# A change to a kernel

A Trainium2 kernel in raw Bass. Each change is traced through the code before it is run; then its result is given, and at the end why.

## The inputs

From the reference program:

~~~python
kernel_name = 'mk_xattn_ffn_d1_seqx_r4_282c24'
~~~

The reference program's inputs, by name, type and shape:

~~~text
x: float32 [32, 256, 256]
ctx_1024: float32 [32, 120, 256]
L0_xattn_Wq: float32 [256, 256]
L0_xattn_Wk: float32 [256, 256]
L0_xattn_Wv: float32 [256, 256]
L0_xattn_Wp: float32 [256, 256]
L0_xattn_bp: float32 [256]
L0_ffn_norm_weight: float32 [256]
L0_ffn_router_weight: float32 [16, 256]
L0_ffn_router_bias: float32 [16]
L0_ffn_fc1_weight: float32 [16, 1024, 256]
L0_ffn_fc1_bias: float32 [16, 1024]
L0_ffn_fc2_weight: float32 [16, 256, 1024]
L0_ffn_fc2_bias: float32 [16, 256]
~~~

## The kernel

This version passes the check below. Parts that the changes do not touch are left out, as marked.

~~~python
import concourse.bass as bass
from concourse import mybir
from contextlib import ExitStack
FP32 = mybir.dt.float32
FP32R = mybir.dt.float32r
BF16 = mybir.dt.bfloat16
FP16 = mybir.dt.float16
I32 = mybir.dt.int32
U32 = mybir.dt.uint32
ALU = mybir.AluOpType
ACT = mybir.ActivationFunctionType
AX = mybir.AxisListType
P = 128
B, S, D = 32, 256, 256
M = 120
H, DH = 16, 16
KD = D // P
TB = S // P
N = B * S
NT = N // P
E = 16
F = 1024
KF = F // P
CAP = N // E
NC = 8
CT = N // NC
TC = NT // NC
GT = CAP // P
GROUPS = ((0, 2), (2, 4), (4, 8), (8, 12), (12, 16))
SA, SB = 32, 16
EPS = 1e-5
SCALE = DH ** -0.5
HP = P // 2
HN, HALVES, HE = 4, 2, 2
MAX_ROW = 3
NQ = TB * HN
NCONST = 7
GMAX = float(CAP) - 0.5
ROUNDS = 8
CLOCK = (24, 8)
ALONE = 2
HT = CT // 2
SMAX = GMAX - NC * HT / 2
# ... lines 44 to 49 stand in the diff
    halves = [XG[u][:, :, :].rearrange("p g d -> p (g d)")[:, HT * v:HT * (v + 1)] for u in range(2) for v in range(2)]
    return logits, columns, halves[0], halves[1], halves[2:4]
def attention_phase(nc, ctx, sem, bank, ident, L, search_tiles, search_consts, x, ctxT, wq, wk, wv, wp, bp, nw, rw, rb, out, xn_table):
    def sb(name, shape, dt):
        return ctx.enter_context(nc.sbuf_tensor(name, shape, dt))
    def pair(name, shape, dt):
        return [sb(f"{name}{u}", shape, dt) for u in range(2)]
    wq_sb, wk_sb, wv_sb, wp_sb = (sb(n, [P, KD, D], FP32) for n in ("wq_sb", "wk_sb", "wv_sb", "wp_sb"))
    bp_sb = sb("bp_sb", [P, D], FP32)
    nw_sb = sb("nw_sb", [P, KD], FP32)
    rw_sb = sb("rw_sb", [P, KD, E], FP32)
    rb_sb = sb("rb_sb", [P, E], FP32)
    minus_half = sb("minus_half", [P, TB], FP32)
    warm = sb("warm", [P, 1], FP32)
    no_max = sb("no_max", [H, S], FP32)
    ones = sb("ones", [HALVES, H * M], FP32)
    X = pair("X", [P, TB, D], FP32)
    XB = pair("XB", [P, TB, D], FP32)
    CTX = pair("CTX", [P, KD, M], FP32)
    bn1, mv1, rstd1 = pair("bn1", [P, TB, 6], FP32), pair("mv1", [P, TB, 2], FP32), pair("rstd1", [P, TB], FP32)
    ve1 = pair("ve1", [P, TB], FP32)
    XN = pair("XN", [P, TB, D], FP32)
    XNT = pair("XNT", [P, KD, S], FP32)
    QH, QL = sb("QH", [P, HE, S], FP32R), sb("QL", [P, HE, S], FP32R)
    KH, KL = sb("KH", [P, HALVES, HE, M], FP32R), sb("KL", [P, HALVES, HE, M], FP32R)
    QX = pair("QX", [P, HN * HE, S], FP32R)
    KX = pair("KX", [P, HN, HALVES, HE, M], FP32R)
    VA = pair("VA", [P, H, DH, 2], FP32)
    NM = pair("NM", [P, TB, H], FP32)
    NMT = sb("NMT", [H, S], FP32R)
    PT = pair("PT", [P, H, S], FP32)
    PVS = sb("PVS", [P, 2, 2 * S], FP32)
    OC, RC, RR = (sb(n, [P, KD, S], FP32) for n in ("OC", "RC", "RR"))
    OT = pair("OT", [P, KD, S], FP32)
    X1 = pair("X1", [P, TB, D], FP32)
    bn2, mv2, rstd2 = pair("bn2", [P, TB, 6], FP32), pair("mv2", [P, TB, 2], FP32), pair("rstd2", [P, TB], FP32)
    ve2 = pair("ve2", [P, TB], FP32)
    XN2 = pair("XN2", [P, TB, D], FP32)
    XN2T = pair("XN2T", [P, KD, S], FP32)
    LT, LPF, odd, _, (not_sign, even) = search_views(search_tiles)
    LP, mx = LPF.rearrange("p (j q) -> p j q", j=TC), search_tiles[3]
    EARLY = TC - TB
    smax_bank = bank[0:2]
    logits_t = bank[0:2]
    def score_bank(b, n):
        return bank[0:2] if known(b) and b == B - 1 and n % 2 else bank[2:4]
    pv_bank = [bank[4], bank[6]]
    value_bank, proj_bank = bank[4], bank[4]
    xn_bank, max_bank, logit_bank = bank[5], bank[5], bank[5]
    key_bank = bank[6]
    query_bank, xn2_bank = bank[7], bank[7]
    wk_loaded, w_loaded = sem("wk_loaded"), sem("w_loaded")
    x_loaded = [sem(f"x_loaded{u}") for u in range(2)]
    ctx_loaded = [sem(f"ctx_loaded{u}") for u in range(2)]
    x1_stored = [sem(f"x1_stored{u}") for u in range(2)]
    xn2_stored = [sem(f"xn2_stored{u}") for u in range(2)]
    qx_moved = [sem(f"qx_moved{u}") for u in range(2)]
    kx_moved = [sem(f"kx_moved{u}") for u in range(2)]
    max_moved = [sem(f"max_moved{u}") for u in range(2)]
    ones_moved = sem("ones_moved")
    oc_moved, rc_moved = sem("oc_moved"), sem("rc_moved")
    pool_const, dve_const, search_const = sem("pool_const"), sem("dve_const"), sem("search_const")
    stats1_a, stats1_ready = sem("stats1_a"), sem("stats1_ready")
    ve1_ready, rstd1_ready = sem("ve1_ready"), sem("rstd1_ready")
    xn_ready, xb_ready = sem("xn_ready"), sem("xb_ready")
    xnT_done, xnT_ready = sem("xnT_done"), sem("xnT_ready")
    q_done, qh_ready, ql_ready = sem("q_done"), sem("qh_ready"), sem("ql_ready")
    k_done, kh_ready, kl_ready = sem("k_done"), sem("kh_ready"), sem("kl_ready")
    v_done, va_ready = sem("v_done"), sem("va_ready")
    smax_done, max_ready = sem("smax_done"), sem("max_ready")
    nmT_done, nmT_ready = sem("nmT_done"), sem("nmT_ready")
    score_done, exp_ready = sem("score_done"), sem("exp_ready")
    pv_done, pvs0_ready, pvs1_ready = sem("pv_done"), sem("pvs0_ready"), sem("pvs1_ready")
    rr_ready, oT_ready = sem("rr_ready"), sem("oT_ready")
    proj_done, x1_ready = sem("proj_done"), sem("x1_ready")
    stats2_a, stats2_ready = sem("stats2_a"), sem("stats2_ready")
    ve2_ready, rstd2_ready = sem("ve2_ready"), sem("rstd2_ready")
    xn2_ready = sem("xn2_ready")
    xn2T_done, xn2T_ready = sem("xn2T_done"), sem("xn2T_ready")
    logit_done, logit_ready = sem("logit_done"), sem("logit_ready")
# ... lines 130 to 545 left out
    def _(pe):
        pe.wait_ge(pool_const, 2)
        pe.wait_ge(wk_loaded, 16)
        def step(i, c):
# ... lines 550 to 692 left out
            def keep_clock(times):
                for _ in range(times):
                    pe.matmul(bank[3][:, 0:HALVES * M], QX[0][:, 0, 0:P], KX[0][:, 0, :, 0, :], start=True, stop=True)
# ... lines 696 to 710 left out
            if last == 3:
                keep_clock(CLOCK[1])
# ... lines 713 to 729 left out
            if last == 1:
                keep_clock(CLOCK[0])
# ... lines 732 to 766 left out
def routed_phase(nc, ctx, sem, bank, ident, L, search_tiles, search_consts, slot_table, first_ranks, xn_table, w1T, b1, w2T, b2, nw, out):
# ... lines 768 to 775 left out
    W1, W2 = sb("W1", [P, KD, F], FP32), sb("W2", [P, KF, D], FP32)
    W1H, W1L = sb("W1H", [P, KD, F], FP32R), sb("W1L", [P, KD, F], FP32R)
    W2H, W2L = sb("W2H", [P, KF, D], FP32R), sb("W2L", [P, KF, D], FP32R)
    B1, NW = sb("B1", [P, E * KF], FP32), sb("NW", [P, KD], FP32)
# ... lines 780 to 791 left out
    before = sb("before", [P, GT, P], FP16)
# ... lines 793 to 802 left out
    HH, HL = pair("HH", [P, KF, CAP], FP32R), pair("HL", [P, KF, CAP], FP32R)
# ... lines 804 to 806 left out
    cand, missed, both = (sb(n, [P, 1], U32) for n in ("cand", "missed", "both"))
# ... lines 808 to 848 left out
    w1_loaded, w2_loaded, c_loaded = sem("w1_loaded"), sem("w2_loaded"), sem("c_loaded")
    w1h_ready, w1l_ready, w2h_ready, w2l_ready = (sem(n) for n in ("w1h_ready", "w1l_ready", "w2h_ready", "w2l_ready"))
    b2_loaded = [sem(f"b2_loaded{u}") for u in range(2)]
    gathered = [sem(f"gathered{u}") for u in range(2)]
    first_ranked = [sem(f"first_ranked{u}") for u in range(2)]
    first_gated = [sem(f"first_gated{u}") for u in range(2)]
    ranked = [sem(f"ranked{u}") for u in range(2)]
    rank_consts, spread_ready, ends_done, ends_ready = (sem(n) for n in ("rank_consts", "spread_ready", "ends_done", "ends_ready"))
# ... lines 857 to 862 left out
    h_done, hf_ready, hh_ready, hl_ready = sem("h_done"), sem("hf_ready"), sem("hh_ready"), sem("hl_ready")
# ... lines 864 to 869 left out
    def _(sp):
# ... lines 871 to 884 left out
        sp.dma_start(NW[:, :], nw).then_inc(c_loaded, 16)
        sp.dma_start(B1[:, :], b1).then_inc(c_loaded, 16)
# ... lines 887 to 895 left out
        rows = table_rows.rearrange("p j s q -> p (j s q)")
        for e in (2, 0, 1, 3):
            sp.dma_start(slot_table.rearrange("(e c j) w -> e c (j w)", e=E, c=NC)[e], rows[e:P:E, :]).then_inc(early_stored, 16)
        for c in range(NC):
            sp.dma_start(slot_table.rearrange("(e c j) w -> c e (j w)", e=E, c=NC)[c, 4:E, :], rows[E * c + 4:E * (c + 1), :]) \
                .then_inc(slot_stored, 16)
        sp.wait_ge(early_stored, 64)
        sp.wait_ge(slot_stored, 16 * NC)
        sp.wait_ge(gathered[1], 16 * GT)
        load_1(2)
        with sp.Fori(1, E // 2 - 1) as i:
            for u in range(2):
                load_1(2 * i + (u + 1))
                load_2(2 * i + u)
                load_b(2 * i + u, u)
        load_1(E - 1)
        load_2(E - 2)
        load_b(E - 2, 0)
        load_2(E - 1)
        load_b(E - 1, 1)
    @block.gpsimd
    def _(pool):
        def lookup(dst, table, rows, done, gs=range(GT)):
            for g in gs:
                pool.indirect_dma_start(out=dst[:, g, :], out_offset=None, in_=table,
                                        in_offset=bass.IndirectOffsetOnAxis(ap=rows[:, g:g + 1], axis=0)).then_inc(done, 16)
        def ranks(i, u):
            e = 2 * i + u
            pool.wait_ge(ri_ready, e - 1)
            pool.sem_inc(pool_passed, 1)
            lookup(RK[u], slot_table, RI[u], ranked[u])
        def gather(i, u):
            e = 2 * i + u
            pool.wait_ge(idx_ready, e + 1)
            pool.wait_ge(xt_done, e - 1)
            pool.sem_inc(pool_passed, 1)
            lookup(XG[u], xn_table, II[u], gathered[u])
        def add_up(i, u, first):
            e = 2 * i + u
            pool.wait_ge(c_ready, e + 1)
            if not first:
                pool.wait_ge(added, 16 * GT * e)
            pool.sem_inc(pool_passed, 1)
            for g in range(GT):
                pool.indirect_dma_start(out=out, in_=C[u][:, g, :], in_offset=None, compute_op=ALU.add,
                                        out_offset=bass.IndirectOffsetOnAxis(ap=IO[u][:, g:g + 1], axis=0)) \
                    .then_inc(added, 16)
        pool.tensor_scalar(minus_half_e[:, :], same_e16[:, :], -0.5, 0.0, ALU.mult, ALU.add).then_inc(weights_ready, 1)
        pool.iota(s_col[:, :], pattern=[[1, GT]], base=0, channel_multiplier=GT,
                  allow_small_or_imprecise_dtypes=True).then_inc(rank_consts, 1)
        pool.iota(first_row[:, :, :], pattern=[[0, 1], [NT, E]], base=0, channel_multiplier=0,
                  allow_small_or_imprecise_dtypes=True).then_inc(rank_consts, 1)
        pool.iota(p_row[:, :], pattern=[[1, P]], base=0, channel_multiplier=0,
                  allow_small_or_imprecise_dtypes=True).then_inc(rank_consts, 1)
        pool.memset(row_of[:, E:E + 2, :], 0).then_inc(rank_consts, 1)
        pool.memset(ones16[:, :], 1.0).then_inc(rank_consts, 1)
        pool.tensor_tensor(expl, L[:, :, :], mx[:, :, :].to_broadcast([P, NT, E]), ALU.subtract).then_inc(lx_ready, 1)
        pool.wait_ge(ex_ready, 1)
        sum_experts(pool, tree, expl, sum_ready)
        pool.wait_ge(w1h_ready, 2)
        pool.tensor_tensor(W1L[:, :, :], W1[:, :, :], W1H[:, :, :].bitcast(FP32), ALU.subtract).then_inc(w1l_ready, 2)
        pool.wait_ge(w2h_ready, 1)
        pool.tensor_tensor(W2L[:, :, :], W2[:, :, :], W2H[:, :, :].bitcast(FP32), ALU.subtract).then_inc(w2l_ready, 1)
        pool.wait_ge(w1h_ready, 4)
        for k in range(KD):
            pool.tensor_tensor(W1_1[:, 1, k, :, :], W1[:, k, :].rearrange("p (f c) -> p f c", c=P),
                               W1_1[:, 0, k, :, :].bitcast(FP32), ALU.subtract).then_inc(w1l_ready, 1)
        pool.wait_ge(first_stored, 16 * FE)
        pool.wait_ge(row_ready, 1)
        def landed(done, count):
            pool.wait_ge(done, 16 * GT * count)
        lookup(FR[0], first_ranks, row_of[:, 0, :], first_ranked[0])
        lookup(FR[1], first_ranks, row_of[:, 1, :], first_ranked[1], range(GT // 2))
        pool.wait_ge(idx_ready, 1)
        lookup(XG[0], xn_table, II[0], gathered[0])
        lookup(FR[1], first_ranks, row_of[:, 1, :], first_ranked[1], range(GT // 2, GT))
        pool.wait_ge(idx_ready, 2)
        lookup(XG[1], xn_table, II[1], gathered[1])
        pool.wait_ge(early_stored, 64)
        pool.wait_ge(probs_ready, 1)
# ... lines 976 to 993 stand in the diff
        gather(2, 0)
        landed(gathered[0], 3)
        ranks(3, 0)
        add_up(0, 1, False)
        landed(added, 2)
        gather(2, 1)
        with pool.Fori(2, E // 2 - 2) as i:
            ranks(i + 1, 1)
            add_up(i - 1, 0, False)
            gather(i + 1, 0)
            ranks(i + 2, 0)
            add_up(i - 1, 1, False)
            gather(i + 1, 1)
        ranks(E // 2 - 1, 1)
        add_up(E // 2 - 3, 0, False)
        gather(E // 2 - 1, 0)
        add_up(E // 2 - 3, 1, False)
        gather(E // 2 - 1, 1)
        add_up(E // 2 - 2, 0, False)
        add_up(E // 2 - 2, 1, False)
        add_up(E // 2 - 1, 0, False)
        for g in range(GT):
            pool.wait_ge(last_c, g + 1)
            if g == 0:
                pool.wait_ge(added, 16 * GT * (E - 1))
            pool.indirect_dma_start(out=out, in_=C[1][:, g, :], in_offset=None, compute_op=ALU.add,
                                    out_offset=bass.IndirectOffsetOnAxis(ap=IO[1][:, g:g + 1], axis=0)).then_inc(added, 16)
        pool.wait_ge(added, 16 * GT * E)
    @block.vector
    def _(dve):
        n = [0]
        def then(ins):
            n[0] += 1
            ins.then_inc(step_dve, 1)
            dve.wait_ge(step_dve, n[0])
        def decide(turn, r, alone=False):
            m = 3 * ROUNDS * turn + (BASE + 3 * r)
            own = slice(0 if alone else HT, CT)
            dve.tensor_scalar(junk[:, own], LT[:, own], cand[:, :].bitcast(FP32), None, ALU.is_ge, ALU.add,
                              accum_out=count16[:, :]).then_inc(count_ready, 1)
            dve.tensor_scalar(bit[(r + 1) % 2][:, :], bit[r % 2][:, :], 1, None, ALU.logical_shift_right) \
                .then_inc(bit_ready, 1)
            dve.wait_ge(bit_ready, ROUNDS * turn + (r + 2))
            dve.tensor_scalar(both[:, :], cand[:, :], bit[(r + 1) % 2][:, :], None, ALU.bitwise_xor).then_inc(step_dve, 1)
            dve.wait_ge(total_done, ROUNDS * turn + (r + 2))
            dve.tensor_scalar(missed[:, :], cnt_bank[:, 0:1], GMAX if alone else SMAX, bit[r % 2][:, :], ALU.is_lt, ALU.mult) \
                .then_inc(step_dve, 1)
            dve.wait_ge(step_dve, m + 2)
            dve.tensor_scalar(cand[:, :], both[:, :], missed[:, :], None, ALU.bitwise_xor).then_inc(step_dve, 1)
            dve.wait_ge(step_dve, m + 3)
        dve.tensor_scalar(junk, LT, 0.0, None, ALU.is_ge, ALU.add, accum_out=count16[:, :]).then_inc(count_ready, 1)
        dve.memset(bit[0][:, :], 1 << 30).then_inc(bit_ready, 1)
        dve.wait_ge(total_done, 1)
        then(dve.tensor_scalar(missed_i[:, :], cnt_bank[:, 0:1], GMAX, None, ALU.is_lt))
        then(dve.tensor_scalar(cand_i[:, :], missed_i[:, :], 31, 31, ALU.logical_shift_left, ALU.arith_shift_right))
        dve.wait_ge(bit_ready, 1)
        then(dve.tensor_scalar(cand[:, :], cand_i[:, :].bitcast(U32), bit[0][:, :], None, ALU.bitwise_xor))
        assert n[0] == BASE
        for r in range(30 % ROUNDS):
            decide(0, r, r < ALONE)
        with dve.Fori(0, 30 // ROUNDS) as turn:
            for r in range(30 % ROUNDS, 30 % ROUNDS + ROUNDS):
                decide(turn, r)
        decide(0, 30, True)
        n[0] = BASE + 3 * 31
        thr = cand[:, :].bitcast(FP32)
        dve.tensor_scalar(gt, LT, thr, None, ALU.is_gt, ALU.add, accum_out=counts[:, 0:1]).then_inc(step_dve, 1)
        dve.tensor_scalar(eq, LT, thr, None, ALU.is_equal, ALU.add, accum_out=counts[:, 1:2]).then_inc(step_dve, 1)
        n[0] += 2
        dve.wait_ge(step_dve, n[0])
        dve.sem_inc(count_ready, 1)
        then(dve.tensor_tensor_scan(gt_count, gt, zero_row[:, :], zero_row[:, 0:1], ALU.add, ALU.add))
        dve.wait_ge(total_done, 33)
        then(dve.tensor_copy(need[:, 0:4], cnt_bank[:, 0:4]))
        dve.tensor_scalar(need[:, 4:5], need[:, 2:3], need[:, 0:1], float(CAP), ALU.subtract, ALU.add).then_inc(need_ready, 1)
        dve.tensor_tensor(need[:, 5:6], need[:, 2:3], need[:, 3:4], ALU.add).then_inc(need_ready, 1)
        dve.wait_ge(need_ready, 2)
        then(dve.tensor_tensor_scan(eq_count, eq, zero_row[:, :], need[:, 5:6], ALU.add, ALU.add))
        dve.scalar_tensor_tensor(prefix, eq_count, need[:, 4:5], gt_count, ALU.min, ALU.add).then_inc(prefix_ready, 1)
        def spread_of(lo, hi):
# ... lines 1074 to 1133 left out
        def find_first(u):
            dve.wait_ge(first_ranked[u], 16 * GT)
            count(u, FR, first_place, range(GT))
            dve.wait_ge(place_ready, u + 1)
            numbers(u, u, first_place)
        def pick_first(u):
            dve.wait_ge(first_gated[u], 16 * GT)
            pick(u, u, first_rows[u], first_place)
        def find(i, u, r):
            if r == 0:
                dve.wait_ge(ranked[u], 16 * GT * i)
                dve.sem_inc(dve_passed, 1)
            count(u, RK, place, (r,))
            if r == GT - 1:
                dve.wait_ge(gathered[u], 16 * GT * i)
                dve.wait_ge(place_ready, 2 * i + u + 1)
                numbers(2 * i + u, u, place)
        def find_gates(i, u):
            e = 2 * i + u
            dve.wait_ge(ranked[u], 16 * GT * i)
            dve.sem_inc(dve_passed, 1)
            pick(e, u, RK[u], place)
            if not isinstance(e, int) or e + 2 < E:
                dve.wait_ge(gate_found, e + 1)
                next_rows(e, u)
        def split_1(e, half):
            fs = slice(F // 2 * half, F // 2 * (half + 1))
            dve.wait_ge(w1h_ready, 2 * e + half + 1)
            dve.wait_ge(h_done, KF * e - KF // 2 * (1 - half))
            dve.tensor_tensor(W1L[:, :, fs], W1[:, :, fs], W1H[:, :, fs].bitcast(FP32), ALU.subtract).then_inc(w1l_ready, 1)
        def split_2(e):
            dve.wait_ge(w2h_ready, e + 1)
            dve.wait_ge(y_done, e)
            dve.tensor_tensor(W2L[:, :, :], W2[:, :, :], W2H[:, :, :].bitcast(FP32), ALU.subtract).then_inc(w2l_ready, 1)
        def columns(i, u):
            e = 2 * i + u
            dve.wait_ge(xt_done, e + 1)
            for k in range(KD):
                ins = dve.tensor_scalar(XTH[u][:, k, :], xt_bank[k][:, :], NW[:, k:k + 1], None, ALU.mult)
            ins.then_inc(xth_ready, 1)
            dve.wait_ge(xth_ready, e + 1)
            for k in range(KD):
                ins = dve.scalar_tensor_tensor(XTL[u][:, k, :], xt_bank[k][:, :], NW[:, k:k + 1],
                                               XTH[u][:, k, :].bitcast(FP32), ALU.mult, ALU.subtract)
            ins.then_inc(xt_ready, 1)
        def low(i, u, f):
            e = 2 * i + u
            dve.wait_ge(hh_ready, KF * e + (f + 1))
            dve.tensor_tensor(HL[u][:, f, :], HF[f % 4], HH[u][:, f, :].bitcast(FP32), ALU.subtract).then_inc(hl_ready, 1)
        def hidden(i, u):
            e = 2 * i + u
            for f in range(KF):
                if f >= KF - GT and (not isinstance(e, int) or e + 2 < E):
                    find(i + 1, u, f - (KF - GT))
                low(i, u, f)
        def contributions(i, u, first=False):
            e = 2 * i + u
            if not first:
                dve.wait_ge(added, 16 * GT * (e - 1))
            if not first or u:
                dve.wait_ge(c_ready, e)
            dve.wait_ge(gate_found, e + 1)
            dve.tensor_copy(GK[u][:, :], all_gates[:, bass.ds(e, 1), :].rearrange("p o g -> p (o g)")).then_inc(gk_ready, 1)
            dve.wait_ge(idx_ready, e + 1)
            dve.tensor_copy(IO[u][:, :], out_row[:, bass.ds(e, 1), :].rearrange("p o g -> p (o g)"))
            dve.wait_ge(y_done, e + 1)
            dve.wait_ge(b2_loaded[u], 16 * (i + 1))
            for j in range(2):
                ins = dve.tensor_tensor(Y0[:, 2 * j:2 * j + 2, :], y_bank[j][:, :].rearrange("p (g d) -> p g d", d=D),
                                        B2[u][:, :].rearrange("p (o d) -> p o d", o=1).to_broadcast([P, 2, D]), ALU.add)
            ins.then_inc(y0_ready, 1)
            dve.wait_ge(y0_ready, e + 2)
            dve.wait_ge(gk_ready, e + 1)
            for g in range(GT):
                ins = dve.tensor_scalar(C[u][:, g, :], Y0[:, g, :], GK[u][:, g:g + 1], None, ALU.mult)
            ins.then_inc(c_ready, 1)
        def turn(i, u):
            e = 2 * i + u
            split_1(e, 0)
            split_1(e, 1)
            columns(i, u)
            find_gates(i + u, 1 - u)
            contributions(i - 1, u, False)
            split_2(e - 1)
            hidden(i, u)
        dve.wait_ge(rank_consts, 5)
        dve.wait_ge(prefix_ready, 1)
        then(dve.tensor_copy(tails[:, 0:TC, 0], prefix[:, P - 1:CT:P]))
        spread_of(0, 2)
        dve.wait_ge(ends_done, 1)
        ends_of(0, 2, first_ends_bank[:, 0:2 * NT])
        dve.wait_ge(ends_ready, 1)
        tiles(0)
        then(dve.tensor_scalar(need[:, 6:7], need[:, 5:6], need[:, 4:5], None, ALU.min))
        dve.tensor_tensor(chosen[:, 0:1], prefix[:, 0:1], need[:, 6:7], ALU.subtract)
        dve.tensor_tensor(chosen[:, 1:CT], prefix[:, 1:CT], prefix[:, 0:CT - 1], ALU.subtract).then_inc(chosen_ready, 1)
        spread_of(2, E)
        dve.wait_ge(sum_ready, 4)
        dve.reciprocal(rsm, tree[3]).then_inc(rsm_ready, 1)
        dve.wait_ge(rsm_ready, 1)
# ... lines 1234 to 1239 stand in the diff
        dve.wait_ge(ends_ready, 3)
        tiles(1)
# ... lines 1242 to 1250 stand in the diff
            if f == 2:
# ... lines 1252 to 1274 stand in the diff
        columns(1, 1)
        find_gates(2, 0)
        contributions(0, 1, True)
        split_2(2)
        hidden(1, 1)
        tiles(4)
        with dve.Fori(2, E // 2 - 1) as i:
            turn(i, 0)
            turn(i, 1)
        turn(E // 2 - 1, 0)
        split_1(E - 1, 0)
        split_1(E - 1, 1)
        columns(E // 2 - 1, 1)
        contributions(E // 2 - 2, 1)
        split_2(E - 2)
        for f in range(KF):
            if f == 2:
                contributions(E // 2 - 1, 0)
                split_2(E - 1)
            low(E // 2 - 1, 1, f)
        dve.wait_ge(added, 16 * GT * (E - 2))
        dve.wait_ge(c_ready, E - 1)
        dve.wait_ge(idx_ready, E)
        dve.tensor_copy(IO[1][:, :], out_row[:, E - 1, :])
        dve.wait_ge(gate_found, E)
        dve.tensor_copy(GK[1][:, :], all_gates[:, E - 1, :]).then_inc(gk_ready, 1)
        dve.wait_ge(gk_ready, E)
        dve.wait_ge(b2_loaded[1], 16 * (E // 2))
        for g in range(GT):
            dve.wait_ge(last_done, g + 1)
            dve.tensor_tensor(Y0[:, g, :], last_bank[g][:, 0:D], B2[1][:, :], ALU.add).then_inc(last_ready, 1)
            dve.wait_ge(last_ready, g + 1)
            dve.tensor_scalar(C[1][:, g, :], Y0[:, g, :], GK[1][:, g:g + 1], None, ALU.mult).then_inc(last_c, 1)
    @block.scalar
    def _(act):
        def split_1(e, half):
            fs = slice(F // 2 * half, F // 2 * (half + 1))
            act.wait_ge(w1_loaded, 16 * (e + 1))
            act.wait_ge(h_done, KF * e - KF // 2 * (1 - half))
            act.activation(W1H[:, :, fs], W1[:, :, fs], ACT.Copy).then_inc(w1h_ready, 1)
        def split_2(e):
            act.wait_ge(w2_loaded, 16 * (e + 1))
            act.wait_ge(y_done, e)
            act.activation(W2H[:, :, :], W2[:, :, :], ACT.Copy).then_inc(w2h_ready, 1)
        def gelu(i, u, f):
            e = 2 * i + u
            act.wait_ge(h_done, KF * e + (f + 1))
            if not isinstance(e, int) or e > 0 or f >= 4:
                act.wait_ge(hl_ready, KF * e + (f - 3))
            act.activation(HF[f % 4], h_bank[f % 4][:, :], ACT.Gelu, bias=B1[:, bass.ds(KF * e + f, 1)]).then_inc(hf_ready, 1)
        def high(i, u, f):
            e = 2 * i + u
            act.wait_ge(hf_ready, KF * e + (f + 1))
            act.activation(HH[u][:, f, :], HF[f % 4], ACT.Copy).then_inc(hh_ready, 1)
        def hidden(i, u, first=False):
            e = 2 * i + u
            for f in range(KF):
                gelu(i, u, f)
                if f == 0 and not first:
                    act.wait_ge(y_done, e - 1)
                if f:
                    high(i, u, f - 1)
            high(i, u, KF - 1)
        act.wait_ge(lx_ready, 1)
        act.activation(expl, expl, ACT.Exp).then_inc(ex_ready, 1)
        def signs(r):
            act.wait_ge(step_dve, BASE + 3 * r)
            with nc.allow_low_precision(reason="a whole number of at most 512"):
                act.activation(sign_of, odd, ACT.Sign, bias=cand[:, :].bitcast(FP32), scale=-1.0, accum_out=sign16[:, :]) \
                    .then_inc(signs_ready, 1)
        for r in range(ALONE, 30):
            signs(r)
            if FIRST_W1 <= r < FIRST_W1 + 4:
                k, half = (r - FIRST_W1) // 2, (r - FIRST_W1) % 2
                w = slice(F // 2 * half, F // 2 * (half + 1))
                if r == FIRST_W1:
                    act.wait_ge(w1_loaded, 16)
                ins = act.activation(W1H[:, k, w], W1[:, k, w], ACT.Copy)
                if half:
                    ins.then_inc(w1h_ready, 1)
# ... lines 1355 to 1361 left out
            if SECOND_W1 <= r < SECOND_W1 + 4:
                k, half = (r - SECOND_W1) // 2, (r - SECOND_W1) % 2
                fs = slice(KF // 2 * half, KF // 2 * (half + 1))
# ... lines 1365 to 1369 left out
        act.wait_ge(c_loaded, 32)
# ... lines 1371 to 1379 left out
        hidden(0, 0, True)
        hidden(0, 1, True)
        with act.Fori(1, E // 2 - 1) as i:
            for u in range(2):
                split_1(2 * i + u, 0)
                split_1(2 * i + u, 1)
                split_2(2 * i + (u - 1))
                hidden(i, u)
        split_1(E - 2, 0)
        split_1(E - 2, 1)
        split_2(E - 3)
        hidden(E // 2 - 1, 0)
        split_1(E - 1, 0)
        split_1(E - 1, 1)
        split_2(E - 2)
        for f in range(KF):
            if f == 2:
                high(E // 2 - 1, 1, f - 1)
                split_2(E - 1)
# ... lines 1399 to 1403 left out
        high(E // 2 - 1, 1, KF - 1)
    @block.tensor
    def _(pe):
        def total(turn, r, alone=False):
            pe.wait_ge(count_ready, ROUNDS * turn + (r + 1))
            ins = pe.matmul(cnt_bank[:, 0:1], same_e16[:, :], count16[:, :], start=True, stop=alone)
            if not alone:
                pe.wait_ge(signs_ready, ROUNDS * turn + (r - ALONE))
                ins = pe.matmul(cnt_bank[:, 0:1], minus_half_e[:, :], sign16[:, :], start=False, stop=True)
            ins.then_inc(total_done, 1)
        pe.wait_ge(weights_ready, 1)
        for r in range(31 % ROUNDS):
            total(0, r, r <= ALONE)
        with pe.Fori(0, 31 // ROUNDS) as turn:
            for r in range(31 % ROUNDS, 31 % ROUNDS + ROUNDS):
                total(turn, r)
        total(0, 31, True)
        pe.wait_ge(count_ready, 33)
        pe.matmul(cnt_bank[:, 0:2], same_e[:, :], counts[:, :], start=True, stop=True)
        pe.matmul(cnt_bank[:, 2:4], same_e_below[:, :], counts[:, :], start=True, stop=True).then_inc(total_done, 1)
        def columns(i, u, first=False):
            e = 2 * i + u
            pe.wait_ge(gathered[u], 16 * GT * (i + 1))
            if not first:
                pe.wait_ge(xt_ready, e)
            for k in range(KD):
                for g in range(GT):
                    ins = pe.transpose(xt_bank[k][:, g * P:(g + 1) * P], XG[u][:, g, k * P:(k + 1) * P], ident[:, :])
            ins.then_inc(xt_done, 1)
        def three(o, wh, wl, xh, xl, first, last):
            pe.matmul(o, wh, xh, start=first, stop=False)
            pe.matmul(o, wh, xl, start=False, stop=False)
            return pe.matmul(o, wl, xh, start=False, stop=last)
        def product(i, u, f, high, low, first=False):
            e = 2 * i + u
            if not first or f >= 4:
                pe.wait_ge(hf_ready, KF * e + (f - 3))
            for k in range(KD):
                ins = three(h_bank[f % 4][:, :], high[k], low[k], XTH[u][:, k, :], XTL[u][:, k, :], k == 0, k == KD - 1)
            ins.then_inc(h_done, 1)
        def up(i, u, fs, first=False):
            e = 2 * i + u
            for f in fs:
                w = slice(f * P, (f + 1) * P)
                if f == 0:
                    pe.wait_ge(xt_ready, e + 1)
                if f % (KF // 2) == 0:
                    pe.wait_ge(w1l_ready, 2 * e + 2 * f // KF + 1)
                product(i, u, f, [W1H[:, k, w] for k in range(KD)], [W1L[:, k, w] for k in range(KD)], first)
        def up_1():
            pe.wait_ge(xt_ready, 2)
            pe.wait_ge(w1l_ready, 4)
            for f in range(KF):
                product(0, 1, f, [HH[1][:, f, k * P:(k + 1) * P] for k in range(KD)],
                        [HH[1][:, f, (KD + k) * P:(KD + k + 1) * P] for k in range(KD)])
        def down_block(o, u, g, f):
            w = slice(g * P, (g + 1) * P)
            return three(o, HH[u][:, f, w], HL[u][:, f, w], W2H[:, f, :], W2L[:, f, :], f == 0, f == KF - 1)
        def down(i, u, between=None):
            e = 2 * i + u
            pe.wait_ge(y0_ready, e + 1)
            pe.wait_ge(w2l_ready, e + 1)
            pe.wait_ge(hl_ready, KF * (e + 1))
            for g in range(GT):
                if g == GT // 2 and between:
                    columns(*between)
                for f in range(KF):
                    ins = down_block(y_bank[g // 2][:, (g % 2) * D:(g % 2 + 1) * D], u, g, f)
            ins.then_inc(y_done, 1)
        def keep_clock(times):
            for _ in range(times):
                pe.matmul(first_ends_bank[:, :], ones16[:, :], spread[:, 8:16, :, :].rearrange("p e c j -> p (e c j)"), start=True, stop=True)
        pe.wait_ge(rank_consts, 5)
        pe.wait_ge(spread_ready, 1)
        pe.matmul(first_ends_bank[:, 0:2 * NT], ones16[:, :], spread[:, 0:2, :, :].rearrange("p e c j -> p (e c j)"),
                  start=True, stop=True).then_inc(ends_done, 1)
        pe.wait_ge(chosen_ready, 1)
        for j in range(TC):
            ins = pe.transpose(taken_bank[j // 4][:, P * (j % 4):P * (j % 4 + 1)], chosen[:, P * j:P * (j + 1)], ident[:, :])
        ins.then_inc(taken_done, 1)
        pe.wait_ge(spread_ready, 2)
        pe.matmul(ends_bank[0][:, 0:6 * NT], ones16[:, :], spread[:, 2:8, :, :].rearrange("p e c j -> p (e c j)"),
# ... lines 1486 to 1498 stand in the diff
        up_1()
        with pe.Fori(0, E // 2 - 2) as i:
            for u in range(2):
                down(i, u, (i + 1, u))
                up(i + 1, u, range(KF))
        down(E // 2 - 2, 0, (E // 2 - 1, 0))
        up(E // 2 - 1, 0, range(KF))
        down(E // 2 - 2, 1, (E // 2 - 1, 1))
        up(E // 2 - 1, 1, range(2))
        down(E // 2 - 1, 0)
        up(E // 2 - 1, 1, range(2, KF))
        pe.wait_ge(w2l_ready, E)
        for f in range(KF):
            pe.wait_ge(hl_ready, KF * (E - 1) + (f + 1))
            for g in range(GT // 2):
                ins = down_block(last_bank[g][:, 0:D], 1, g, f)
                if f == KF - 1:
                    ins.then_inc(last_done, 1)
        pe.wait_ge(y0_ready, E)
        for g in range(GT // 2, GT):
            for f in range(KF):
                ins = down_block(last_bank[g][:, 0:D], 1, g, f)
            ins.then_inc(last_done, 1)
def program(nc, x, ctxT, wq, wk, wv, wp, bp, nw, rw, rb, w1T, b1, w2T, b2, out):
    xn_table = nc.dram_tensor("xn_table", [N, D], FP32, kind="Internal").ap()
    slot_table = nc.dram_tensor("slot_table", [E * NT, 2 * P], FP32, kind="Internal").ap()
    first_ranks = nc.dram_tensor("first_ranks", [FE * NT, P], FP32, kind="Internal").ap()
    with ExitStack() as ctx:
        def sem(name):
            return ctx.enter_context(nc.semaphore(name))
        bank = [ctx.enter_context(nc.psum_tensor(f"bank{n}", [P, 512], FP32)) for n in range(8)]
        ident = ctx.enter_context(nc.sbuf_tensor("ident", [P, P], FP32))
        L = ctx.enter_context(nc.sbuf_tensor("L", [P, NT, E], FP32))
        search_consts = [ctx.enter_context(nc.sbuf_tensor(name, shape, dt)) for name, shape, dt in
                         (("same_e", [P, P], FP32), ("same_e_below", [P, P], FP32), ("same_e16", [P, P], FP16),
                          ("zero_row", [P, CT], FP32))]
        search_tiles = [ctx.enter_context(nc.sbuf_tensor(name, shape, FP32)) for name, shape in
                        (("hf4", [P, 4, CAP]), ("XG0", [P, GT, D]), ("XG1", [P, GT, D]), ("gate_total", [P, NT, 1]))]
        with ExitStack() as phase:
            attention_phase(nc, phase, sem, bank, ident, L, search_tiles, search_consts, x, ctxT, wq, wk, wv, wp, bp, nw, rw, rb, out, xn_table)
        with ExitStack() as phase:
            routed_phase(nc, phase, sem, bank, ident, L, search_tiles, search_consts, slot_table, first_ranks, xn_table, w1T, b1, w2T, b2,
                         nw, out.rearrange("b s d -> (b s) d"))
def kernel(**inputs):
    import numpy as np
    import concourse.bacc as bacc
    from concourse.bass_utils import run_bass_kernel_spmd
    t = np.ascontiguousarray
    def by_head(w):
        return t(np.reshape(np.transpose(np.reshape(w, (D, HN, HALVES, HE, DH)), (0, 3, 2, 4, 1)), (D, D)))
    laid = {
        "x": t(inputs["x"]),
        "ctxT": t(np.transpose(inputs["ctx_1024"], (0, 2, 1))),
        "wq": by_head(inputs["L0_xattn_Wq"]), "wk": by_head(inputs["L0_xattn_Wk"]),
        "wv": t(inputs["L0_xattn_Wv"]),
        "wp": t(np.reshape(np.transpose(np.reshape(inputs["L0_xattn_Wp"], (2, KD, 4, DH, D)), (1, 2, 3, 0, 4)), (D, D))),
        "bp": t(inputs["L0_xattn_bp"]),
        "nw": t(np.transpose(np.reshape(inputs["L0_ffn_norm_weight"], (KD, P)))),
        "rw": t(np.transpose(inputs["L0_ffn_router_weight"])), "rb": t(inputs["L0_ffn_router_bias"]),
        "w1T": t(np.transpose(inputs["L0_ffn_fc1_weight"], (0, 2, 1))),
        "b1": t(np.transpose(np.reshape(inputs["L0_ffn_fc1_bias"], (E * KF, P)))),
        "w2T": t(np.transpose(inputs["L0_ffn_fc2_weight"], (0, 2, 1))),
        "b2": t(inputs["L0_ffn_fc2_bias"]),
    }
    nc = bacc.Bacc("TRN2", target_bir_lowering=False, num_devices=1)
    args = [nc.dram_tensor(f"{name}_dram", a.shape, mybir.dt.from_np(a.dtype), kind="ExternalInput").ap()
            for name, a in laid.items()]
    out = nc.dram_tensor("out_dram", (B, S, D), FP32, kind="ExternalOutput").ap()
    program(nc, *args, out)
    r = run_bass_kernel_spmd(nc, [{f"{name}_dram": a for name, a in laid.items()}], core_ids=[0])
    return r.results[0]["out_dram"]
~~~

## The check

Each version is built for the chip and then run in the instruction-level simulator with its race detector on. The run must end, and the outputs must be finite and agree with the reference within bounds. A version can fail by a data race, a semaphore race, a deadlock, NaN or inf, wrong values, a read of memory that it has not written, or a refusal by the build. The simulator fills memory that was never written with NaN and refuses most reads of bytes that still belong to an earlier tile.

## Change 1, to the kernel above

~~~diff
--- before.py
+++ after.py
@@ -44,6 +44,7 @@
 BASE = 3
 FIRST_W1, FIRST_W2, SECOND_W1 = 3, 8, 20
 FE = 2
+BEFORE_GATES, BEFORE_FIRST = 30, 11
 def search_views(tiles):
     hf4, XG = tiles[0], tiles[1:3]
     logits, columns = (hf4[:, 2 * v:2 * (v + 1), :].rearrange("p n s -> p (n s)") for v in range(2))
@@ -976,18 +977,19 @@
         landed(gathered[1], 1)
         ranks(1, 0)
         landed(ranked[0], 1)
+        gather(1, 0)
+        landed(gathered[0], 2)
         lookup(first_rows[0], slot_table, row_of[:, 0, :], first_gated[0])
         landed(first_gated[0], 1)
         lookup(first_rows[1], slot_table, row_of[:, 1, :], first_gated[1])
-        gather(1, 0)
-        landed(gathered[0], 2)
+        landed(first_gated[1], 1)
         ranks(1, 1)
         landed(ranked[1], 1)
+        gather(1, 1)
+        landed(gathered[1], 2)
         pool.wait_ge(slot_stored, 16 * NC)
         ranks(2, 0)
         landed(ranked[0], 2)
-        gather(1, 1)
-        landed(gathered[1], 2)
         ranks(2, 1)
         add_up(0, 0, True)
         landed(added, 1)
@@ -1234,6 +1236,9 @@
         dve.tensor_tensor(probs[:, :, :], expl, rsm.to_broadcast([P, NT, E]), ALU.mult).then_inc(probs_ready, 1)
         find_first(0)
         gate_values()
+        dve.wait_ge(c_loaded, 32)
+        columns(0, 0)
+        find_first(1)
         dve.wait_ge(ends_done, 2)
         ends_of(2, 8, ends_bank[0][:, 0:6 * NT])
         ends_of(8, 16, ends_bank[1][:, :])
@@ -1242,9 +1247,6 @@
         dve.wait_ge(row_ready, 2)
         next_rows(0, 0)
         next_rows(1, 1)
-        dve.wait_ge(c_loaded, 32)
-        columns(0, 0)
-        find_first(1)
         dve.wait_ge(table_ready, 1)
         dve.sem_inc(y0_ready, 1)
         for f in range(KF):
@@ -1252,23 +1254,30 @@
                 tiles(2)
             if f == 5:
                 columns(0, 1)
+            if f == KF - 1:
+                find(1, 0, 0)
+                find(1, 0, 1)
             low(0, 0, f)
+        find(1, 0, 2)
+        find(1, 0, 3)
         for f in range(KF):
-            if f < GT:
-                find(1, 0, f)
             low(0, 1, f)
         split_1(2, 0)
         split_1(2, 1)
         columns(1, 0)
         pick_first(0)
+        contributions(0, 0, True)
+        split_2(1)
         pick_first(1)
         find_gates(1, 0)
+        for f in range(KF):
+            if f == GT:
+                for r in range(GT):
+                    find(1, 1, r)
+                find_gates(1, 1)
+            low(1, 0, f)
         for r in range(GT):
-            find(1, 1, r)
-        find_gates(1, 1)
-        contributions(0, 0, True)
-        split_2(1)
-        hidden(1, 0)
+            find(2, 0, r)
         tiles(3)
         split_1(3, 0)
         split_1(3, 1)
@@ -1486,13 +1495,13 @@
                   start=True, stop=True)
         pe.matmul(ends_bank[1][:, :], ones16[:, :], spread[:, 8:16, :, :].rearrange("p e c j -> p (e c j)"),
                   start=True, stop=True).then_inc(ends_done, 1)
+        keep_clock(BEFORE_GATES)
         pe.wait_ge(gates_ready, 1)
         for j in range(TC):
             ins = pe.transpose(gates_bank[j // 4][:, P * (j % 4):P * (j % 4 + 1)], gates[:, j, :], ident[:, :])
         ins.then_inc(gates_t_done, 1)
-        keep_clock(6)
         columns(0, 0, True)
-        keep_clock(12)
+        keep_clock(BEFORE_FIRST)
         up(0, 0, range(5), True)
         columns(0, 1)
         up(0, 0, range(5, KF), True)
~~~

### Trace

1. The diff, hunk by hunk.
- Constants: `BEFORE_GATES, BEFORE_FIRST = 30, 11`.
- Pool: `gather(1, 0)` and `gather(1, 1)` move earlier, and `landed(first_gated[1], 1)` is added. Touches XG, II, RK, `first_rows`, `gathered`, `ranked`, `first_gated`.
- Vector, first part: the `c_loaded` wait, `columns(0, 0)` and `find_first(1)` move ahead of `ends_of(2, 8, ...)`, `ends_of(8, 16, ...)` and `tiles(1)`. Touches `xt_bank`, `ends_bank`, `xt_ready`, `idx_ready`.
- Vector, second part: `find(1, 0, r)` moves to the end of expert 0, `contributions(0, 0, True)` and `split_2(1)` move up, and `hidden(1, 0)` is opened into `low`, `find(1, 1, r)` and `find(2, 0, r)`.
- Tensor: `keep_clock(6)` after the gate transposes becomes `keep_clock(30)` before `gates_ready`, and 12 becomes 11.

2. Pool order. Can `gather(1, 0)` deadlock ahead of the `first_rows` lookups?
- It waits `idx_ready >= 3` and `xt_done >= 1`.
- The third `idx_ready` comes from `numbers(2, 0, place)` in `find(1, 0, 3)`. That needs `ranked[0] >= 64`, `gathered[0] >= 64` and `place_ready >= 3`.
- `ranked[0]` was filled by `ranks(1, 0)` just before, which needs `ri_ready >= 1` from `next_rows(0, 0)`.
- Vector reaches `find(1, 0, 3)` before `pick_first(0)`, its own first waiter on `first_gated`. No cycle here.

3. Second round.
- `gather(1, 1)` needs `idx_ready >= 4` from `find(1, 1, 3)`, now at f = 4 of expert 2. That find waits `ranked[1] >= 64`, from `ranks(1, 1)`, which follows `landed(gathered[0], 2)`. It needs `ri_ready >= 2`, given by `next_rows(1, 1)`.
- `find(2, 0, 0)` waits `ranked[0] >= 128`. `ranks(2, 0)` needs `ri_ready >= 3`, given by `find_gates(1, 0)` through `next_rows(2, 0)`, before the loop.
- `find(2, 0, 3)` waits `gathered[0] >= 128`, already landed, and `place_ready >= 5`: two firsts, then (1,0), (1,1), (2,0). The count agrees.

4. Is `place` overwritten before its gates are picked? The order is `find(1, 0)`, `find_gates(1, 0)`, `find(1, 1)`, `find_gates(1, 1)`, `find(2, 0)`. Each pick precedes the next count. RK[0] is reloaded only after `ri_ready` 3, behind `find_gates(1, 0)` in the code order.

5. `contributions(0, 0, True)` early.
- It waits `gate_found >= 1` after `pick_first(0)`, then `y_done >= 1`.
- PE `down(0, 0)` needs `y0_ready >= 1`, `w2l_ready >= 1` and `hl_ready >= 8`, then `columns(1, 0)` with `xt_ready >= 2`. All come from earlier Vector or Pool work, so `y_done` arrives.
- `split_2(1)` waits `w2h_ready >= 2` and `y_done >= 1`. ACT gives the former without needing a later Vector step in the printed lines. No cycle.

6. Does `columns(0, 0)` ahead of `ends_of` hang? It waits `xt_done >= 1`. PE gets there after `gates_ready` (from `gate_values()`, earlier by its place) and `gathered[0] >= 64` (after `find_first(0)`). `find_first(1)` needs the second half of `FR[1]`, which Pool issues after `idx_ready` 1. No dependence on `ends_of` is printed.

7. `keep_clock(30)` rewrites `first_ends_bank`, which Vector read in `ends_of(0, 2, first_ends_bank[:, 0:2 * NT])`. PE has passed `chosen_ready >= 1`, which Vector signals after `ends_ready >= 1`. That read is ordered. Operand `spread[:, 8:16]` is covered by `spread_ready >= 2`.

8. What did the old position of `columns(0, 0)` protect?
- PE's first writes to `h_bank` are `product(0, 0, f)` for f = 0..3. With `first=True` and f < 4 they skip the `hf_ready` wait. The remaining waits are `xt_ready >= 1` and `w1l_ready >= 1`.
- Before the change, `xt_ready` 1 came after both `ends_of` calls and `ends_ready >= 3`, so every `ends_bank` read was finished by then.
- After it, `xt_ready` 1 comes before both reads. Is any `ends_bank` inside `h_bank`?

9. The bank assignment is among the left-out lines 808 to 848, so it has to be narrowed by what is printed.
- There are 8 banks. In the loops `h_bank` holds four [P, 512] fp32 outputs, `xt_bank` two and `y_bank` two. `columns(*between)` writes `xt_bank` in the middle of `down`, while h tiles are being drained around it. These roles are live together and fill all 8, so `ends_bank` must lie in one of them.
- Is it `xt_bank`? In the passing code PE `columns(0, 0, True)` waits only for `gathered[0]`, which follows `idx_ready` 1 from `find_first(0)`, before `ends_of`. It would overwrite unread ends. Excluded.
- Is it `y_bank`? The first y write waits `y0_ready >= 1`, raised by `dve.sem_inc(y0_ready, 1)` straight after `dve.wait_ge(table_ready, 1)`. That guard suits the drain of the gate transposes. `gates_bank` cannot be xt, since `columns(0, 0, True)` follows the transposes with no wait for a drain. In h it would have no visible guard, because `table_ready` was waited only after `xt_ready` 1. So the two `gates_bank` tiles fit y alone.
- `ends_bank` cannot share with `gates_bank`: the gate transposes may run before `ends_of(2, 8)` reads. That leaves h for both `ends_bank` tiles.

10. The consequence on this schedule.
- PE issues `columns(0, 0, True)`, then 11 clock matmuls, then waits `xt_ready >= 1`. Vector raises it, then enters `find_first(1)`, which waits `first_ranked[1] >= 64` and runs four counts and `numbers(1, ...)`. Only then does it read `ends_bank[0][:, 0:384]` and `ends_bank[1][:, :]`.
- PE meanwhile writes `h_bank[0]` to `h_bank[3]` with `start=True`. No semaphore puts `ends_ready` or `ends_of` before that.
- The Trainium skill's PSUM page says the hardware does not arbitrate two engines on the same bank and quadrant, and that guarding is by bank. Vector's queue being in order does not help: the wait value PE uses is raised before the reads.

11. Could `w1l_ready >= 1` close it? It is raised by Pool from `W1` and `W1H`, both prepared during the threshold search on ACT, with no link to `ends_of`. It does not close it. The f = 4 wait on `hf_ready` comes after all four banks have been written.

12. Weighing. Waits in Pool and the later Vector order close with no deadlock. The fault met first is PE's h writes against Vector's unread `ends_bank`, unordered once `xt_ready` 1 is signalled early. Its one weak point is the unseen bank list, though the printed waits leave only h. The race detector should report this before wrong ranks could reach the output. The forecast is a data race.

Verdict before the run: it fails with a data race (chance of passing: 24 in 100).

### Result

The version failed with a data race.

~~~text
PsumBankConflict: PSUM bank conflict (core 0): DVE READ(bank4) and the earlier PE WRITE(bank4) both use PSUM bank 4, partitions 0-31, and nothing orders them: the earlier instruction is PE instruction #2620 and engine DVE is only synchronized with PE instructions through #2591.
Prior Instruction I-6067 :  PE Matmult out=[dt.float32@bank4_set:[[512, 128], [1, 512]]] in=[dt.float32r@XTH0_set+512:[[1024, 128], [1, 512]], dt.float32r@W1L_set+1280:[[2048, 128], [1, 128]]] start_tensor_calc=False stop_tensor_calc=True tile_size=(128, 128) tile_position=(0, 0)  update:S[h_done]++1
Current Instruction I-4691 : DVE TensorCopy wait:S[ends_done]>=2 out=[dt.float16@ends_set+128:[[1024, 128], [1, 384]]] in=[dt.float32@bank4_set:[[512, 128], [1, 384]]]  update:S[ends_ready]++1
~~~

## Trying a fix

Steps 8 to 10 found this fault. The message's PE Matmult into bank 4, counting on `h_done`, is their unguarded h write; its DVE TensorCopy, 384 columns wide and counting on `ends_ready`, is `ends_of(2, 8, ...)`. PE must see `ends_ready` at 3 before its first `up`.

~~~diff
--- before.py
+++ after.py
@@ -1503,4 +1503,5 @@
         columns(0, 0, True)
         keep_clock(BEFORE_FIRST)
+        pe.wait_ge(ends_ready, 3)
         up(0, 0, range(5), True)
         columns(0, 1)
~~~

Vector itself waits for `ends_ready` 3 after both late `ends_of` calls, so that count puts both bank reads before every h write. Vector needs only `find_first(1)` and `ends_done` 2 to reach it, and neither needs `up`, so no cycle appears. The remaining risk is `tiles(1)` and `next_rows`, which also used to precede `xt_ready` 1: an unseen operand of theirs may share a tile that gelu overwrites. `tiles(2)` already runs amid gelu, which makes that unlikely. Chance of passing: 85 in 100.

The patched version passed the check.

The pass confirms that `pe.wait_ge(ends_ready, 3)` closes no cycle and removes the reported fault; the patched version was not run on a chip. The patch cures it. The early `columns(0, 0)` is kept, but expert 0's first products can no longer overlap `find_first(1)` or the two late `ends_of` calls. That the unseen operands of `tiles(1)` and `next_rows` stay apart from gelu's tile rests on the passing check. The body of `ends_of` is left out: the message shows the read of `ends_bank[0]` raising `ends_ready` by one, while that the second late read does the same is inferred from the count of 3.

## Why change 1 failed

The deciding rule is that reuse of a PSUM bank by another engine needs a semaphore path from the last read to the new write. It comes from the message and the Trainium skill's PSUM page. Before the change, both `ends_of` calls stood ahead of `columns(0, 0)` on Vector, so `xt_ready` 1 implied the reads. A chip would be harmed: overlap raises a collision with wrong data, and a product that lands first replaces the ends.

The trace in hindsight. The forecast of a data race was right. Step 8 decided it by asking what the old place of `columns(0, 0)` protected, and step 10 gave the order. Step 11 has one detail wrong: ACT prepares only `W1H`, while `W1` arrives by a load that ACT awaits with `act.wait_ge(w1_loaded, 16)`. Its conclusion stands. Step 9 rested on left-out bank lines and derived that both `ends_bank` tiles lie in `h_bank`. The message confirms this for `ends_bank[0]`; neither run shows where `ends_bank[1]` lies. The doubt in step 12 about the unseen bank list is settled for that one bank. The patched version keeps the Pool order and the later Vector order that steps 2 to 5 closed, and it ran to the end in the simulator. The trace named no second fault, and the check of the patched version found none.

To carry over. When a step that raises a semaphore is moved ahead of PSUM reads, list every bank whose next TensorE write waits on that semaphore, and check whether the moved reads are from one of those banks under another name. If they are, put them before the write with another wait, or move them back ahead of that step.
